# A change to a kernel

A Trainium2 kernel in raw Bass. Each change is traced through the code before it is run; then its result is given, and at the end why.

## The inputs

From the reference program:

~~~python
kernel_name = 'mk_seq_preln_d1_jaxref_r8_d4a0fb'
~~~

The reference program's inputs, by name, type and shape:

~~~text
L0_attn_x: float32 [2, 1024, 128]
L0_attn_Wq: float32 [512, 128]
L0_attn_Wk: float32 [512, 128]
L0_attn_Wv: float32 [1024, 128]
L0_attn_Wg: float32 [1024, 128]
L0_attn_Wo: float32 [128, 1024]
L0_attn_gn_weight: float32 [1024]
L0_attn_gn_bias: float32 [1024]
L0_ffn_centroids: float32 [8, 128]
L0_ffn_ln_g: float32 [8, 128]
L0_ffn_ln_b: float32 [8, 128]
L0_ffn_W1: float32 [8, 128, 512]
L0_ffn_b1: float32 [8, 512]
L0_ffn_W2: float32 [8, 512, 128]
L0_ffn_b2: float32 [8, 128]
~~~

## The kernel

This version passes the check below. Parts that the changes do not touch are left out, as marked.

~~~python
from contextlib import ExitStack
import numpy as np
import concourse.bass as bass
from concourse import mybir
F32 = mybir.dt.float32
F32R = mybir.dt.float32r
I32 = mybir.dt.int32
U32 = mybir.dt.uint32
ALU = mybir.AluOpType
ACT = mybir.ActivationFunctionType
AX = mybir.AxisListType
ds = bass.ds
P = 128
B, T, HID = 2, 1024, 128
H, D, V = 8, 64, 128
NC = T // P
HP = H // 2
E, F = 8, 512
FC = F // P
EPS = 1e-5
NTOK = B * T
NT = NTOK // P
# ... lines 23 to 28 stand in the diff
def _col(n):
    global _at
    _at += n
    return slice(_at - n, _at)
C_ID = _col(P)
# ... lines 34 to 38 left out
C_MASK = _col(P)
# ... lines 40 to 46 left out
C_ONES = _col(P)
# ... lines 48 to 76 left out
def preln_retention_moe_kernel(nc, x_in, wqkvg_in, wo_in, gn_in, cen_in, lng_in, lnb_in,
                               w1_in, b1_in, w2_in, b2_in, const_in, out):
    ctx = ExitStack()
    with ctx:
        def sb(name, shape, dt=F32):
            return ctx.enter_context(nc.sbuf_tensor(name, shape, dt))
        def sem(name):
            return ctx.enter_context(nc.semaphore(name))
        bucket = nc.dram_tensor("bucket", (ROWS, ROW), F32, kind="Internal").ap()
        cst = sb("cst", [P, C_ALL])
        x_all = sb("x_all", [P, B, NC, HID])
# ... lines 88 to 108 left out
        prob = sb("prob", [P, B, 2, 512])
# ... lines 110 to 113 left out
        x2 = sb("x2", [P, B, HID])
        z2 = sb("z2", [P, B, HID])
        x2T = sb("x2T", [P, B, P])
        rows = sb("rows", [P, B, ROW])
# ... lines 118 to 124 left out
        st_z = small[:, 112:124].rearrange("p (g s) -> p g s", g=B)
        var_z, mean_z, rs_z, rs2_z, pool_z, nb_z = [small[:, 124 + 2 * k:126 + 2 * k] for k in range(6)]
        tmp_z = [small[:, 136 + 2 * k:138 + 2 * k] for k in range(3)]
        eps_x = small[:, 142:158]
        st_u = sb("st_u", [P, B, H, 6])
        ve_u, rs_u, mean_u, nb_u = [small[:, 158 + 16 * k:174 + 16 * k].rearrange("p (b h) -> p b h", b=B) for k in range(4)]
        tmp_u = [small[:, 222 + 8 * k:230 + 8 * k] for k in range(3)]
        bankA, bankB, bankC, bankD = [ctx.enter_context(nc.psum_tensor(f"bank{c}", [P, 512], F32)) for c in "ABCD"]
        ring = [bankA, bankD, bankB, bankC]
        bankU = [[ctx.enter_context(nc.psum_tensor(f"bankU{b}{par}", [P, 512], F32)) for par in range(2)] for b in range(B)]
        route = sb("route", [P, 128])
        best, first = [route[:, 2 * k:2 * k + 2] for k in range(2)]
        eq, chosen, before, placed = [route[:, 16 + 16 * k:32 + 16 * k].rearrange("p (b e) -> p b e", b=B) for k in range(4)]
# ... lines 138 to 161 left out
        mask_t = cst[:, C_MASK].unsqueeze(1).broadcast_to([P, HP, P])
# ... lines 163 to 174 left out
        wo_in_sem = sem("wo_in_sem")
        w1_in_sem = sem("w1_in_sem")
        w2_in_sem = sem("w2_in_sem")
        b_in = [sem("b1_in_sem"), sem("b2_in_sem")]
        w_hi_done, w_lo_done = sem("w_hi_done"), sem("w_lo_done")
        x_var, x_rstd, x_nb = sem("x_var"), sem("x_rstd"), sem("x_nb")
        xn_done = sem("xn_done")
        xT_mm, xT_hi_done, xT_lo_done = sem("xT_mm"), sem("xT_hi_done"), sem("xT_lo_done")
        g_mm, sg_done = sem("g_mm"), sem("sg_done")
        qk_mm, rot_mul, rot_add = sem("qk_mm"), sem("rot_mul"), sem("rot_add")
        v_mm, v_low_done, v_high_done = sem("v_mm"), sem("v_low_done"), sem("v_high_done")
# ... lines 186 to 191 stand in the diff
        z_var, z_rstd, z_nb, z2_done, rn_done, rs_done = (sem(n) for n in ("z_var", "z_rstd", "z_nb", "z2_done", "rn_done", "rs_done"))
        cen_mm, cen_done = sem("cen_mm"), sem("cen_done")
        x2T_mm, x2T_done, lg_mm, lg_done = sem("x2T_mm"), sem("x2T_done"), sem("lg_mm"), sem("lg_done")
        filled = sem("filled")
        fill_in = [sem(f"fill_in{n}") for n in range(NC)]
        pay_out = [sem(f"pay_out{b}") for b in range(B)]
        dve = sem("dve_chain")
        pool_init, pool_chain = sem("pool_init"), sem("pool_chain")
        chosen_done, rank_mm, rank_read, to_row_done, id_done = (
            sem(n) for n in ("chosen_done", "rank_mm", "rank_read", "to_row_done", "id_done"))
        plan_done = sem("plan_done")
# ... lines 203 to 257 left out
        def _(pool):
            chain = {"base": 0, "n": 0}
            def link(ins):
                chain["n"] += 1
                ins.then_inc(pool_chain, 1)
                pool.wait_ge(pool_chain, chain["base"] + chain["n"])
# ... lines 264 to 269 left out
            def rstd(out_ap, in_ap):
                return pool.tensor_tensor(out_ap, in_ap, half_row[:, 0:in_ap.shape[1]], ALU.pow)
            def rstd_heads(n, b):
                pool.wait_ge(u_var, 2 * n + b + 1)
                link(rstd(rs_u[:, b, :], ve_u[:, b, :]))
                pool.tensor_tensor(nb_u[:, b, :], mean_u[:, b, :], rs_u[:, b, :], ALU.mult).then_inc(u_rstd, 1)
            def rotate(n, i):
                pool.wait_ge(rot_mul, 4 * n + i + 1)
                pool.tensor_tensor(rotated(n, i), rotated(n, i), rot_sin[:, i % 2, :], ALU.add).then_inc(rot_add, 1)
            def gate(n, j):
                pool.wait_ge(za_done, 4 * n + j + 1)
                y = yT[:, 2 * j:2 * j + 2, :].rearrange("p h n -> p (h n)")
                pool.tensor_tensor(y, y, sg[:, ds(n % 2, 1), 2 * j:2 * j + 2, :].rearrange("p a h n -> p (a h n)"),
                                   ALU.mult).then_inc(y_done, 1)
            def name_rows(n):
                pool.tensor_copy(rows[:, :, 2 * HID:2 * HID + 1].rearrange("p b c -> p (b c)").bitcast(U32),
                                 cst[:, C_TOK][:, ds(n * B, B)]).then_inc(id_done, 1)
            def rows_ready(n):
                pool.wait_ge(to_row_done, n + 1)
                pool.wait_ge(rn_done, n + 1)
                pool.wait_ge(rs_done, n + 1)
                pool.wait_ge(id_done, n + 1)
            def to_bucket():
                for b in range(B):
# ... lines 294 to 336 stand in the diff
                pool.tensor_tensor(nb_x[:, c], mean_x[:, c], rs_x[:, c], ALU.mult).then_inc(x_nb, 1)
            rstd_x(0, slice(0, 2 * B))
# ... lines 339 to 362 stand in the diff
                pool.indirect_dma_start(out=out.rearrange("b t d -> (b t) d"), in_=eout[:, k % RING, :], in_offset=None,
                                        out_offset=bass.IndirectOffsetOnAxis(
                                            ap=erow[:, k % LOADS, 2 * HID:2 * HID + 1].bitcast(U32), axis=0),
                                        bounds_check=last_token, oob_is_err=False).then_inc(e_out[k % RING], 16)
# ... lines 367 to 369 left out
        def _(act):
            def normalise_x(n):
# ... lines 372 to 375 left out
                for b in range(B):
                    a = act.activation(xn[:, b, :], x_all[:, b, ds(n, 1), :].rearrange("p a d -> p (a d)"), ACT.Identity,
                                       scale=rs_x[:, ds(n * B + b, 1)], bias=nb_x[:, ds(n * B + b, 1)])
                a.then_inc(xn_done, 1)
# ... lines 380 to 391 stand in the diff
                    if prev2:
                        act.wait_ge(y_done, 4 * n - 7 + j)
                    act.activation(sg[:, ds(n % 2, 1), 2 * j:2 * j + 2, :].rearrange("p a h n -> p (a h n)"),
                                   ring[j][:, :], ACT.Silu).then_inc(sg_done, 1)
            def weigh_heads(n, j):
                act.wait_ge(zT_mm, 4 * n + 1 + j)
                for h in (2 * j, 2 * j + 1):
                    a = act.activation(yT[:, h, :], bankU[j // 2][j % 2][:, (h % 2) * 256:(h % 2) * 256 + 256], ACT.Identity,
                                       scale=gn[:, 0, h:h + 1], bias=gn[:, 1, h:h + 1])
                a.then_inc(za_done, 1)
            def copy_x2(n, bank):
                act.wait_ge(x2T_mm, n + 1)
                act.activation(x2T[:, :, :].rearrange("p b t -> p (b t)"), bank[:, 0:B * P], ACT.Copy).then_inc(x2T_done, 1)
            def copy_logits(n, bank):
                act.wait_ge(lg_mm, n + 1)
                act.activation(logit[:, :, :].rearrange("p b e -> p (b e)"), bank[:, 256:256 + B * E], ACT.Copy).then_inc(lg_done, 1)
            def copy_v(n, i, done):
                act.wait_ge(v_mm, 4 * n + i + 1)
                act.activation(v_sb[:, i // 2, 512 * (i % 2):512 * (i % 2) + 512], ring[i][:, :], ACT.Copy).then_inc(done, 1)
            def copy_qk(n):
# ... lines 412 to 445 stand in the diff
                if i == 0:
                    normalise_x(0)
                elif i == 1:
                    x_high(0)
            normalise_x(1)
            open_gate(0, False)
            for i in range(4):
                copy_v(0, i, v_low_done if i < 2 else v_high_done)
            x_high(1)
# ... lines 455 to 467 stand in the diff
            def fetch_weights(k):
                j = k % RING
                e = act.value_load(expert_i[0:1, k:k + 1], min_val=0, max_val=E - 1)
                act.activation(w1_cur[:, j % 2, :], w1[:, ds(e * F, F)], ACT.Copy)
                act.activation(b1_cur[:, j, :], b1[:, ds(e * FC, FC)], ACT.Copy).then_inc(w1_done, 1)
# ... lines 473 to 482 left out
        def _(pe):
# ... lines 484 to 487 left out
            def x_turn(n):
                pe.wait_ge(xn_done, n + 1)
                for b in range(B):
                    mm = pe.transpose(bankU[0][1][:, b * P:(b + 1) * P], xn[:, b, :], ident)
                mm.then_inc(xT_mm, 1)
            def project_qk(n, free, values):
                pe.wait_ge(xT_lo_done, n + 1)
                for i in range(4):
                    pe.wait_ge(free, values[i])
                    s = slice(1024 + 512 * (i % 2), 1536 + 512 * (i % 2))
                    split3(ring[i][:, :], xT_hi[:, i // 2, :], xT_lo[:, i // 2, :], w_hi[:, s], w_lo[:, s]).then_inc(qk_mm, 1)
            def project_g(n, prev3):
                pe.wait_ge(xT_lo_done, n + 1)
                for j in range(4):
# ... lines 502 to 505 left out
                    for c in (2 * j, 2 * j + 1):
                        s = slice(c * P, (c + 1) * P)
                        mm = split3(ring[j][:, (c % 2) * 256:(c % 2) * 256 + 256], w_hi[:, s], w_lo[:, s],
                                    xT_hi[:, :, :].rearrange("p b t -> p (b t)"), xT_lo[:, :, :].rearrange("p b t -> p (b t)"))
                    mm.then_inc(g_mm, 1)
            def project_v(n, prev2, prev):
                for i in range(4):
                    if not prev:
                        pe.wait_ge(rot_mul, 4 * n + i + 1)
                    elif i == 0:
                        if prev2:
                            pe.wait_ge(x2_done, n - 1)
                        else:
                            pe.wait_ge(sg_done, 4 * n + 1)
                    elif i >= 2:
                        pe.wait_ge(st_done, 2 * n - 3 + i)
                    else:
                        pe.wait_ge(sg_done, 4 * n + 2)
                    s = slice(2048 + 512 * (i % 2), 2560 + 512 * (i % 2))
# ... lines 525 to 530 stand in the diff
                    if j == 1 and has_x:
                        pe.wait_ge(xT_lo_done, n + 3)
                    for h in (2 * j, 2 * j + 1):
                        for b in range(B):
                            c = (h % 2) * 256 + b * P
                            mm = pe.transpose(bankU[j // 2][j % 2][:, c:c + P], z[:, b, h * V:(h + 1) * V], ident)
                    mm.then_inc(zT_mm, 1)
            def turn_qk(n, odd):
                for i in range(4):
                    pe.wait_ge(rot_add, 4 * n + i + 1)
                    pe.wait_ge(v_low_done if i < 2 else v_high_done, 2 * n + i % 2 + 1)
                    for p in range(HP):
                        mm = pe.transpose(ring[i][:, p * P:(p + 1) * P], rotated_at(odd, i)[:, p * P:(p + 1) * P], ident)
                    mm.then_inc(qkT_mm, 1)
            def rank_tokens(n, bank):
                pe.wait_ge(chosen_done, n + 1)
                o = bank[:, 0:B * E]
                pe.matmul(o, cst[:, C_TRI], chosen.rearrange("p b e -> p (b e)"), start=True, stop=False)
                pe.matmul(o, cst[:, C_ONES], before.rearrange("p b e -> p (b e)"), start=False, stop=True).then_inc(rank_mm, 1)
            def scores(n, b):
                pe.wait_ge(qkT_done, 4 * n + 2 * b + 2)
                for h in range(H):
                    par, p = h % 2, h // 2
                    q = qkT[par * D:(par + 1) * D, 2 * b, p * P:(p + 1) * P]
                    k = qkT[par * D:(par + 1) * D, 2 * b + 1, p * P:(p + 1) * P]
                    mm = pe.matmul(ring[2 * b + par][:, p * P:(p + 1) * P], k, q, start=True, stop=True)
# ... lines 557 to 566 stand in the diff
                                       start=(h == 0), stop=(h == H - 1))
                return mm
            def project_out(n):
                pe.wait_ge(y_done, 4 * n + 4)
                for b in range(B):
                    for h in range(H):
                        mm = pe.matmul(bankA[:, b * HID:(b + 1) * HID], yT[:, h, b * P:(b + 1) * P], wo[:, h, :],
                                       start=(h == 0), stop=(h == H - 1))
                mm.then_inc(wo_mm, 1)
            def retain(n, b, prev):
                pe.wait_ge(sc_done, 4 * n + 2 * b + 2)
# ... lines 578 to 586 left out
                for p in range(HP):
                    for par in range(2):
                        h = 2 * p + par
                        mm = pe.matmul(bankU[b][par][:, p * V:(p + 1) * V], prob[:, b, par, p * P:(p + 1) * P],
                                       v_sb[:, b, h * V:(h + 1) * V], start=not prev, stop=True, skip_group_check=True)
                mm.then_inc(u_mm, 1)
            def update_state(n, b, odd):
                pe.wait_ge(sg_done, 4 * n + 7 + b)
                for h in range(H):
                    par, p = h % 2, h // 2
                    mm = pe.matmul([bankB, bankC][b][par * D:(par + 1) * D, p * V:(p + 1) * V],
                                   rotated_at(odd, 2 * b + 1)[:, h * D:(h + 1) * D], v_sb[:, b, h * V:(h + 1) * V], start=True, stop=True)
                mm.then_inc(st_mm, 1)
            def turn_x2(n, bank):
                pe.wait_ge(x2_done, n + 1)
                for b in range(B):
                    mm = pe.transpose(bank[:, b * P:(b + 1) * P], x2[:, b, :], ident)
                mm.then_inc(x2T_mm, 1)
            def logits(n, bank):
                pe.wait_ge(x2T_done, n + 1)
# ... lines 607 to 673 stand in the diff
            project_g(0, False)
            pe.wait_ge(w_lo_done, 2)
            project_qk(0, sg_done, [1, 2, 3, 4])
            pe.wait_ge(w_lo_done, 3)
# ... lines 678 to 696 stand in the diff
                mm = pe.matmul(bankC[:, 0:E], cst[:, C_ONES], a[:, B - 1, :], start=(i == 0), stop=(i == 1))
            mm.then_inc(totals_mm, 1)
            pe.wait_ge(rank_read, NC)
            def turn_rows(k):
# ... lines 701 to 703 left out
                pe.transpose([bankA, bankB][k % 2][:, 0:P], erow[:, k % LOADS, HID:2 * HID], ident).then_inc(ezT_mm, 1)
            def first_layer(k):
# ... lines 706 to 709 left out
                for c in range(FC):
                    mm = pe.matmul(bankU[0][k % 2][:, c * P:(c + 1) * P], w1_cur[:, k % 2, c * P:(c + 1) * P], exT[:, k % 2, :],
                                   start=True, stop=True)
                mm.then_inc(h_mm, 1)
            def second_layer(k):
# ... lines 715 to 720 left out
                for c in range(FC):
                    if last:
                        pe.wait_ge(hid_part, c + 1)
                    mm = pe.matmul(bankU[1][k % 2][:, 0:HID], hidT[:, k % 2, c, :], w2_cur[:, k % RING, c * HID:(c + 1) * HID],
# ... lines 725 to 736 left out
        def _(eng):
            chain = {"base": 0, "n": 0}
            def link(ins):
                chain["n"] += 1
                ins.then_inc(dve, 1)
                eng.wait_ge(dve, chain["base"] + chain["n"])
            def merge_stats(st, mean, tmp):
                eng.tensor_tensor(tmp[0], st[:, :, 1], st[:, :, 4], ALU.subtract)
                eng.tensor_tensor(tmp[1], st[:, :, 2], st[:, :, 5], ALU.add)
                link(eng.tensor_tensor(tmp[2], st[:, :, 1], st[:, :, 4], ALU.add))
                eng.tensor_scalar(mean, tmp[2], -0.5, None, ALU.mult)
                link(eng.tensor_tensor(tmp[0], tmp[0], tmp[0], ALU.mult))
                link(eng.scalar_tensor_tensor(out=tmp[1], in0=tmp[0], scalar=P / 4.0, in1=tmp[1], op0=ALU.mult, op1=ALU.add))
# ... lines 750 to 753 left out
            def rotate(n, i):
# ... lines 755 to 766 left out
                eng.tensor_tensor(rot_sin[:, i % 2, :].rearrange("p (h s d) -> p h s d", h=H, s=2), src[:, :, ::-1, :], sin,
                                  ALU.mult).then_inc(rot_mul, 1)
            def head_stats(n, b):
                eng.wait_ge(u_mm, 2 * n + b + 1)
                for h in range(H):
                    ins = eng.bn_stats(st_u[:, b, h, :], bankU[b][h % 2][:, (h // 2) * V:(h // 2 + 1) * V])
                link(ins)
                merge_stats(st_u[:, b, :, :], mean_u[:, b, :], tmp_u)
                eng.scalar_tensor_tensor(out=ve_u[:, b, :], in0=tmp_u[1], scalar=1.0 / V,
                                         in1=eps_t[:, ds(n, 1), :].rearrange("p a h -> p (a h)"),
                                         op0=ALU.mult, op1=ALU.add).then_inc(u_var, 1)
            def gate(n, j):
# ... lines 779 to 784 stand in the diff
                if has_prev:
                    ins = eng.tensor_tensor(state[:, b, :], bank[:, :], state[:, b, :], ALU.add)
                else:
                    ins = eng.tensor_copy(state[:, b, :], bank[:, :])
                ins.then_inc(st_done, 1)
            def copy_v(n, i):
                eng.wait_ge(v_mm, 4 * n + i + 1)
                eng.tensor_copy(v_sb[:, 0, 512 * i:512 * i + 512], ring[i][:, :]).then_inc(v_low_done, 1)
            def per_token(ap, n):
                return ap.unsqueeze(2).broadcast_to([P, B, n])
            def place_tokens(n, bank):
                eng.wait_ge(rank_mm, n + 1)
                eng.tensor_tensor(placed, bank[:, 0:B * E].rearrange("p (b e) -> p b e", b=B), chosen,
                                  ALU.mult).then_inc(rank_read, 1)
                eng.wait_ge(rank_read, n + 1)
                with nc.allow_low_precision(reason="a sum of whole numbers below 2 ** 24, one of them not zero"):
                    eng.tensor_reduce(to_row[:, :], placed, AX.X, ALU.add).then_inc(to_row_done, 1)
            def choose(n):
                eng.wait_ge(lg_done, n + 1)
                link(eng.tensor_tensor(before[:, 0, :], before[:, 1, :], chosen[:, 1, :], ALU.add))
                link(eng.tensor_reduce(best, logit[:, :, :], AX.X, ALU.max))
                link(eng.tensor_tensor(eq, logit[:, :, :], per_token(best, E), ALU.is_ge))
                link(eng.tensor_tensor(eq, eq, cst[:, C_FIRST].unsqueeze(1).broadcast_to([P, B, E]), ALU.mult))
                link(eng.tensor_reduce(first, eq, AX.X, ALU.max))
# ... lines 809 to 876 stand in the diff
                    for b in range(B):
                        ins = eng.bn_stats(st_x[:, n * B + b, :], x_all[:, b, n, :])
                link(ins)
                c = slice(n0 * B, n1 * B)
                merge_stats(st_x[:, c, :], mean_x[:, c], [t[:, c] for t in tmp_x])
                eng.tensor_scalar(ve_x[:, c], tmp_x[1][:, c], 1.0 / P, EPS, ALU.mult, ALU.add).then_inc(x_var, 1)
# ... lines 883 to 892 left out
            eng.wait_ge(c_in[1], 16)
            eng.tensor_copy(before[:, 1, :], cst[:, C_BASE])
            for i in range(4):
                rotate(0, i)
# ... lines 897 to 919 stand in the diff
            link(eng.tensor_reduce(ntile, over, AX.X, ALU.add))
            link(eng.tensor_tensor_scan(tile_end, ntile, zero8, 0.0, ALU.add, ALU.add))
            link(eng.tensor_tensor(below, tile_end.unsqueeze(1).broadcast_to([1, SLOTS, E]),
                                   cst[0:1, C_SLOT].unsqueeze(2).broadcast_to([1, SLOTS, E]), ALU.is_le))
            eng.tensor_tensor(below2, below[:, :, 0:E - 1], ntile[:, 0:E - 1].unsqueeze(1).broadcast_to([1, SLOTS, E - 1]), ALU.mult)
# ... lines 925 to 976 left out
    ins = {
        "x": c(a(L0_attn_x)),
        "wqkvg": c(np.concatenate([a(w) for w in (L0_attn_Wg, L0_attn_Wq, L0_attn_Wk, L0_attn_Wv)], 0).T),
        "wo": c(a(L0_attn_Wo).reshape(HID, H, V).transpose(2, 1, 0)),
        "gn": c(np.stack([a(L0_attn_gn_weight), a(L0_attn_gn_bias)]).reshape(2, H, V).transpose(2, 0, 1)),
        "cen": c(a(L0_ffn_centroids).T),
# ... lines 983 to 996 left out
~~~

## The check

Each version is built for the chip and then run in the instruction-level simulator with its race detector on. The run must end, and the outputs must be finite and agree with the reference within bounds. A version can fail by a data race, a semaphore race, a deadlock, NaN or inf, wrong values, a read of memory that it has not written, or a refusal by the build. The simulator fills memory that was never written with NaN and refuses most reads of bytes that still belong to an earlier tile.

## Change 1, to the kernel above

~~~diff
--- before.py
+++ after.py
@@ -23,6 +23,7 @@
 SLOTS = NT + E - 1
 RING = 4
 LOADS = 8
+ACT_HEADS = 5
 ROW = 2 * HID + 8
 ROWS = E * NTOK + (SLOTS - NT) * P
 _at = 0
@@ -186,6 +187,7 @@
         qkT_mm, qkT_done = sem("qkT_mm"), sem("qkT_done")
         sc_mm, sc_done = sem("sc_mm"), sem("sc_done")
         u_mm, u_var, u_rstd, z_done = sem("u_mm"), sem("u_var"), sem("u_rstd"), sem("z_done")
+        z_dve = sem("z_dve")
         st_mm, st_done = sem("st_mm"), sem("st_done")
         zT_mm, za_done, y_done, y_dve = sem("zT_mm"), sem("za_done"), sem("y_done"), sem("y_dve")
         wo_mm, x2_done = sem("wo_mm"), sem("x2_done")
@@ -294,43 +296,58 @@
                     pool.indirect_dma_start(out=bucket, in_=rows[:, b, :], in_offset=None,
                                             out_offset=bass.IndirectOffsetOnAxis(ap=to_row[:, b:b + 1], axis=0),
                                             bounds_check=last_row, oob_is_err=False).then_inc(pay_out[b], 16)
-            def step(n, prev2, prev, cur, next1, next2):
+            def rstd_tokens(n):
+                pool.wait_ge(z_var, n + 1)
+                rstd(rs_z, tmp_z[2]).then_inc(z_rstd, 1)
+                pool.wait_ge(z_rstd, 2 * n + 1)
+                link(pool.tensor_tensor(pool_z, rs_z, rs_z, ALU.mult))
+                link(pool.tensor_tensor(pool_z, pool_z, var_z, ALU.mult))
+                link(pool.tensor_tensor(pool_z, pool_z, eps_x[:, 0:B], ALU.add))
+                rstd(rs2_z, pool_z).then_inc(z_rstd, 1)
+            def add_rows(n, stored):
+                if stored:
+                    for b in range(B):
+                        pool.wait_ge(pay_out[b], 16 * n)
+                name_rows(n)
+                pool.wait_ge(z2_done, n + 1)
+                pool.tensor_tensor(rows[:, :, 0:HID], x2[:, :, :], z2[:, :, :], ALU.add).then_inc(rs_done, 1)
+            def step(n, prev2, prev):
                 if prev:
                     gate(n - 1, 0)
-                    if cur:
-                        gate(n - 1, 1)
-                if next1:
-                    for i in range(4):
-                        rotate(n + 1, i)
+                    gate(n - 1, 1)
+                for i in range(4):
+                    rotate(n + 1, i)
                 if prev:
                     gate(n - 1, 2)
-                if prev2 and (next1 or not cur):
-                    rows_ready(n - 2)
-                if prev and cur:
+                    if prev2:
+                        rows_ready(n - 2)
                     gate(n - 1, 3)
-                if prev2 and (next1 or not cur):
+                if prev2:
                     to_bucket()
-                if cur:
-                    rstd_heads(n, 0)
-                    if prev2 and not next1:
-                        rows_ready(n - 2)
-                    rstd_heads(n, 1)
-                if prev2 and cur and not next1:
-                    to_bucket()
-                if prev:
-                    pool.wait_ge(z_var, n)
-                    rstd(rs_z, tmp_z[2]).then_inc(z_rstd, 1)
-                    pool.wait_ge(z_rstd, 2 * n - 1)
-                    link(pool.tensor_tensor(pool_z, rs_z, rs_z, ALU.mult))
-                    link(pool.tensor_tensor(pool_z, pool_z, var_z, ALU.mult))
-                    link(pool.tensor_tensor(pool_z, pool_z, eps_x[:, 0:B], ALU.add))
-                    rstd(rs2_z, pool_z).then_inc(z_rstd, 1)
-                    if prev2:
-                        for b in range(B):
-                            pool.wait_ge(pay_out[b], 16 * n - 16)
-                    name_rows(n - 1)
-                    pool.wait_ge(z2_done, n)
-                    pool.tensor_tensor(rows[:, :, 0:HID], x2[:, :, :], z2[:, :, :], ALU.add).then_inc(rs_done, 1)
+                rstd_heads(n, 0)
+                rstd_heads(n, 1)
+                if prev:
+                    rstd_tokens(n - 1)
+                    add_rows(n - 1, prev2)
+            def last_step():
+                n = NC - 1
+                for j in range(4):
+                    gate(n - 1, j)
+                rstd_heads(n, 0)
+                rstd_heads(n, 1)
+                rows_ready(n - 2)
+                to_bucket()
+                rstd_tokens(n - 1)
+                add_rows(n - 1, True)
+                gate(n, 2)
+                pool.wait_ge(fill_in[n - 1], 16)
+                rows_ready(n - 1)
+                to_bucket()
+                rstd_tokens(n)
+                add_rows(n, True)
+                pool.wait_ge(fill_in[n], 32)
+                rows_ready(n)
+                to_bucket()
             def rstd_x(i, c):
                 pool.wait_ge(x_var, i + 1)
                 link(rstd(rs_x[:, c], ve_x[:, c]))
@@ -339,24 +356,19 @@
             for i in range(4):
                 rotate(0, i)
             rstd_x(1, slice(2 * B, NT))
-            step(0, False, False, True, True, True)
-            step(1, False, True, True, True, True)
+            step(0, False, False)
+            step(1, False, True)
             for n in range(NC - 2):
                 pool.wait_ge(fill_in[n], 16)
             links = 3 + 2
             base = chain["n"]
             with pool.Fori(2, NC - 2) as n:
                 chain.update(base=(n - 2) * links + base, n=0)
-                step(n, True, True, True, True, True)
+                step(n, True, True)
                 assert chain["n"] == links, chain["n"]
             chain.update(base=(NC - 4) * links + base, n=0)
-            step(NC - 2, True, True, True, True, False)
-            step(NC - 1, True, True, True, False, False)
-            pool.wait_ge(fill_in[NC - 2], 16)
-            step(NC, True, True, False, False, False)
-            pool.wait_ge(fill_in[NC - 1], 32)
-            rows_ready(NC - 1)
-            to_bucket()
+            step(NC - 2, True, True)
+            last_step()
             for k in range(SLOTS):
                 pool.wait_ge(eo_done, k + 1)
                 pool.wait_ge(e_in[k % LOADS], 16 * (k // LOADS + 1))
@@ -380,12 +392,12 @@
             def x_high(n):
                 act.wait_ge(xT_mm, n + 1)
                 act.activation(xT_hi[:, :, :].rearrange("p b t -> p (b t)"), bankU[0][1][:, 0:B * P], ACT.Copy).then_inc(xT_hi_done, 1)
-            def normalise_heads(n, b):
+            def normalise_heads(n, b, heads):
                 act.wait_ge(u_rstd, 2 * n + b + 1)
-                for h in range(H):
+                for h in heads:
                     a = act.activation(z[:, b, h * V:(h + 1) * V], bankU[b][h % 2][:, (h // 2) * V:(h // 2 + 1) * V], ACT.Identity,
                                        scale=rs_u[:, b, h:h + 1], bias=nb_u[:, b, h:h + 1])
-                a.then_inc(z_done, 1)
+                return a
             def open_gate(n, prev2):
                 for j in range(4):
                     act.wait_ge(g_mm, 4 * n + j + 1)
@@ -412,34 +424,37 @@
                 for i in range(4):
                     act.wait_ge(qkT_mm, 4 * n + i + 1)
                     act.activation(qkT[:, i, :], ring[i][:, :], ACT.Copy).then_inc(qkT_done, 1)
-            def step(n, prev2, prev, cur, next1, next2):
+            def step(n, prev, next2):
                 if prev:
                     for j in range(4):
                         weigh_heads(n - 1, j)
-                        if j == 1 and not cur:
-                            copy_logits(n - 2, bankB)
-                if next1:
-                    open_gate(n + 1, prev)
+                open_gate(n + 1, prev)
                 if next2:
                     normalise_x(n + 2)
-                if cur:
-                    normalise_heads(n, 0)
-                    normalise_heads(n, 1)
-                if next1:
-                    copy_v(n + 1, 2, v_high_done)
-                    copy_v(n + 1, 3, v_high_done)
-                if prev and next1:
+                normalise_heads(n, 0, range(H)).then_inc(z_done, 1)
+                normalise_heads(n, 1, range(HP))
+                if prev:
                     copy_x2(n - 1, bankU[0][0])
+                normalise_heads(n, 1, range(HP, H)).then_inc(z_done, 1)
+                copy_v(n + 1, 2, v_high_done)
+                copy_v(n + 1, 3, v_high_done)
                 if next2:
                     x_high(n + 2)
-                if next1:
-                    copy_qk(n + 1)
-                if prev and next1:
+                if prev:
                     copy_logits(n - 1, bankU[0][0])
-                if not next1:
-                    copy_x2(n - 1, bankB)
-                if not cur:
-                    copy_logits(n - 1, bankB)
+                copy_qk(n + 1)
+            def last_step():
+                n = NC - 1
+                for j in range(4):
+                    weigh_heads(n - 1, j)
+                normalise_heads(n, 0, range(H)).then_inc(z_done, 1)
+                copy_x2(n - 1, bankB)
+                normalise_heads(n, 1, range(ACT_HEADS)).then_inc(z_done, 1)
+                copy_logits(n - 1, bankB)
+                for j in range(4):
+                    weigh_heads(n, j)
+                copy_x2(n, bankB)
+                copy_logits(n, bankB)
             for i in range(3):
                 act.wait_ge(w_in[i], 16)
                 act.activation(w_hi[:, 1024 * i:1024 * i + 1024], w_raw[:, 1024 * i:1024 * i + 1024], ACT.Copy).then_inc(w_hi_done, 1)
@@ -455,13 +470,12 @@
             copy_qk(0)
             act.wait_ge(x_nb, 2)
             act.wait_ge(small_in, 64)
-            step(0, False, False, True, True, True)
-            step(1, False, True, True, True, True)
+            step(0, False, True)
+            step(1, True, True)
             with act.Fori(2, NC - 2) as n:
-                step(n, True, True, True, True, True)
-            step(NC - 2, True, True, True, True, False)
-            step(NC - 1, True, True, True, False, False)
-            step(NC, True, True, False, False, False)
+                step(n, True, True)
+            step(NC - 2, True, False)
+            last_step()
             act.wait_ge(plan_done, 1)
             for w in (w1_in_sem, w2_in_sem, b_in[0]):
                 act.wait_ge(w, 16)
@@ -525,6 +539,8 @@
                     split3(ring[i][:, :], xT_hi[:, i // 2, :], xT_lo[:, i // 2, :], w_hi[:, s], w_lo[:, s]).then_inc(v_mm, 1)
             def turn_z(n, logits_read, has_x):
                 pe.wait_ge(z_done, 2 * n + 2)
+                if isinstance(n, int) and n == NC - 1:
+                    pe.wait_ge(z_dve, 1)
                 for j in range(4):
                     if j == 0 and logits_read is not None:
                         pe.wait_ge(lg_done, logits_read)
@@ -557,10 +573,10 @@
                     if h >= H - 2:
                         mm.then_inc(sc_mm, 1)
             def project_out_pair(n, j):
-                if j % 2 == 0:
-                    pe.wait_ge(y_done, 4 * n + j // 2 + 1)
+                if j == 2:
+                    pe.wait_ge(y_done, 4 * n + 1)
                 else:
-                    pe.wait_ge(y_dve, j // 2 + 1)
+                    pe.wait_ge(y_dve, min(j, 2) + 1)
                 for h in (2 * j, 2 * j + 1):
                     for b in range(B):
                         mm = pe.matmul([bankC, bankU[0][0]][b][:, 0:HID], yT[:, h, b * P:(b + 1) * P], wo[:, h, :],
@@ -607,67 +623,56 @@
                 for b in range(B):
                     mm = pe.matmul(bank[:, 256 + b * E:256 + (b + 1) * E], x2T[:, b, :], centred[:, :], start=True, stop=True)
                 mm.then_inc(lg_mm, 1)
-            def step(n, odd, prev2, prev, cur, next1, next2):
-                if cur:
-                    scores(n, 0)
-                    scores(n, 1)
-                if prev:
-                    turn_z(n - 1, (n - 1 if cur else n - 2) if prev2 else None, next1)
-                if next1:
-                    project_qk(n + 1, sc_done, [4 * n + i + 1 for i in range(4)])
-                if not cur:
-                    logits(n - 2, bankB)
-                    pe.wait_ge(rank_read, n - 2)
-                    project_out_pair(n - 1, 0)
-                    project_out_pair(n - 1, 1)
-                if cur and not next1:
-                    retain(n, 0, prev)
+            def step(n, odd, prev2, prev, next2):
+                scores(n, 0)
+                scores(n, 1)
+                if prev:
+                    turn_z(n - 1, n - 1 if prev2 else None, True)
+                project_qk(n + 1, sc_done, [4 * n + i + 1 for i in range(4)])
                 if prev2:
-                    if next1:
-                        pe.wait_ge(rot_mul, 4 * n + 5)
-                        rank_tokens(n - 2, bankA)
-                    elif cur:
-                        pe.wait_ge(sc_done, 4 * n + 4)
-                        rank_tokens(n - 2, bankC)
-                    else:
-                        pe.wait_ge(x2_done, n - 1)
-                        rank_tokens(n - 2, bankA)
-                if next1:
-                    retain(n, 0, prev)
-                if next1:
-                    project_g(n + 1, prev2)
-                if cur:
-                    retain(n, 1, prev)
-                if prev and cur:
-                    if next1:
-                        pe.wait_ge(sg_done, 4 * n + 5)
-                    else:
-                        pe.wait_ge(sc_done, 4 * n + 1)
+                    pe.wait_ge(rot_mul, 4 * n + 5)
+                    rank_tokens(n - 2, bankA)
+                retain(n, 0, prev)
+                project_g(n + 1, prev2)
+                retain(n, 1, prev)
+                if prev:
+                    pe.wait_ge(sg_done, 4 * n + 5)
                     project_out(n - 1)
-                if not cur:
-                    project_out_pair(n - 1, 2)
-                    project_out_pair(n - 1, 3).then_inc(wo_mm, 1)
-                if next1:
-                    update_state(n, 0, odd)
-                    update_state(n, 1, odd)
-                    project_v(n + 1, prev, True)
-                    if prev:
-                        pe.wait_ge(z_done, 2 * n + 1)
-                        turn_x2(n - 1, bankU[0][0])
-                elif cur:
-                    pe.wait_ge(sc_done, 4 * n + 3)
-                    turn_x2(n - 1, bankB)
-                else:
-                    pe.wait_ge(lg_done, n - 1)
-                    turn_x2(n - 1, bankB)
-                    logits(n - 1, bankB)
+                update_state(n, 0, odd)
+                update_state(n, 1, odd)
+                if prev:
+                    pe.wait_ge(z_done, 2 * n + 1)
+                    turn_x2(n - 1, bankU[0][0])
+                project_v(n + 1, prev, True)
+                if prev:
+                    logits(n - 1, bankU[0][0])
                 if next2:
                     pe.wait_ge(z_done, 2 * n + 1)
                     x_turn(n + 2)
-                if next1:
-                    turn_qk(n + 1, 1 - odd)
-                if next1 and prev:
-                    logits(n - 1, bankU[0][0])
+                turn_qk(n + 1, 1 - odd)
+            def last_step():
+                n = NC - 1
+                scores(n, 0)
+                scores(n, 1)
+                turn_z(n - 1, n - 1, False)
+                retain(n, 0, True)
+                pe.wait_ge(sc_done, 4 * n + 4)
+                rank_tokens(n - 2, bankC)
+                retain(n, 1, True)
+                pe.wait_ge(sc_done, 4 * n + 1)
+                project_out(n - 1)
+                pe.wait_ge(sc_done, 4 * n + 3)
+                turn_x2(n - 1, bankB)
+                logits(n - 1, bankB)
+                turn_z(n, n - 1, False)
+                rank_tokens(n - 1, bankA)
+                pe.wait_ge(rank_read, n - 1)
+                for j in range(4):
+                    mm = project_out_pair(n, j)
+                mm.then_inc(wo_mm, 1)
+                pe.wait_ge(lg_done, n)
+                turn_x2(n, bankB)
+                logits(n, bankB)
             pe.wait_ge(id_in, 16)
             x_turn(0)
             pe.wait_ge(w_lo_done, 1)
@@ -678,19 +683,18 @@
             project_v(0, False, False)
             x_turn(1)
             turn_qk(0, 0)
-            step(0, 0, False, False, True, True, True)
+            step(0, 0, False, False, True)
             pe.wait_ge(c_in[1], 16)
             pe.wait_ge(small_in, 64)
             pe.matmul(bankU[0][0][:, 256:256 + E], cst[:, C_ONES], cen[:, :], start=True, stop=True).then_inc(cen_mm, 1)
             pe.wait_ge(wo_in_sem, 16)
             pe.wait_ge(cen_done, 1)
-            step(1, 1, False, True, True, True, True)
+            step(1, 1, False, True, True)
             with pe.Fori(1, NC // 2 - 1) as m:
                 for odd in range(2):
-                    step(2 * m + odd, odd, True, True, True, True, True)
-            step(NC - 2, 0, True, True, True, True, False)
-            step(NC - 1, 1, True, True, True, False, False)
-            step(NC, 0, True, True, False, False, False)
+                    step(2 * m + odd, odd, True, True, True)
+            step(NC - 2, 0, True, True, False)
+            last_step()
             pe.wait_ge(x2_done, NC)
             rank_tokens(NC - 1, bankA)
             for i, a in enumerate((before, chosen)):
@@ -779,6 +783,12 @@
                 eng.wait_ge(za_done, 4 * n + j + 1)
                 y = yT[:, 2 * j:2 * j + 2, :].rearrange("p h n -> p (h n)")
                 eng.tensor_tensor(y, y, sg[:, n % 2, 2 * j:2 * j + 2, :].rearrange("p h n -> p (h n)"), ALU.mult).then_inc(y_dve, 1)
+            def normalise_heads(n, b, heads):
+                eng.wait_ge(u_rstd, 2 * n + b + 1)
+                for h in heads:
+                    ins = eng.tensor_scalar(z[:, b, h * V:(h + 1) * V], bankU[b][h % 2][:, (h // 2) * V:(h // 2 + 1) * V],
+                                            rs_u[:, b, h:h + 1], nb_u[:, b, h:h + 1], ALU.mult, ALU.add)
+                ins.then_inc(z_dve, 1)
             def state_add(n, b, has_prev):
                 eng.wait_ge(st_mm, 2 * n + b + 1)
                 bank = [bankB, bankC][b]
@@ -809,68 +819,87 @@
                 link(eng.tensor_tensor(chosen, eq, per_token(first, E), ALU.is_equal))
                 eng.tensor_tensor(before[:, 1, :], before[:, 0, :], chosen[:, 0, :], ALU.add).then_inc(chosen_done, 1)
                 eng.wait_ge(chosen_done, n + 1)
-            def step(n, prev2, prev, cur, next1, next2):
-                if cur:
-                    for i in range(4):
-                        eng.wait_ge(sc_mm, 4 * n + i + 1)
-                        eng.tensor_tensor(prob[:, i // 2, i % 2, :].rearrange("p (h n) -> p h n", h=HP),
-                                          ring[i][:, :].rearrange("p (h n) -> p h n", h=HP), mask_t, ALU.mult).then_inc(sc_done, 1)
-                if not cur:
-                    gate(n - 1, 1)
+            def mask_scores(n):
+                for i in range(4):
+                    eng.wait_ge(sc_mm, 4 * n + i + 1)
+                    eng.tensor_tensor(prob[:, i // 2, i % 2, :].rearrange("p (h n) -> p h n", h=HP),
+                                      ring[i][:, :].rearrange("p (h n) -> p h n", h=HP), mask_t, ALU.mult).then_inc(sc_done, 1)
+            def token_stats(n):
+                eng.wait_ge(x2_done, n + 1)
+                for b in range(B):
+                    ins = eng.bn_stats(st_z[:, b, :], x2[:, b, :])
+                link(ins)
+                merge_stats(st_z, mean_z, tmp_z)
+                eng.tensor_scalar(var_z, tmp_z[1], 1.0 / P, None, ALU.mult)
+                eng.tensor_scalar(tmp_z[2], tmp_z[1], 1.0 / P, EPS, ALU.mult, ALU.add).then_inc(z_var, 1)
+            def add_residual(n):
+                eng.wait_ge(wo_mm, n + 1)
+                eng.tensor_tensor(x2[:, :, :], x_all[:, :, ds(n, 1), :].rearrange("p b a d -> p b (a d)"),
+                                  bankA[:, 0:B * HID].rearrange("p (b d) -> p b d", b=B), ALU.add).then_inc(x2_done, 1)
+            def add_last_residual(n):
+                eng.wait_ge(wo_mm, n + 1)
+                for b in range(B):
+                    ins = eng.tensor_tensor(x2[:, b, :], x_all[:, b, n, :], [bankC, bankU[0][0]][b][:, 0:HID], ALU.add)
+                ins.then_inc(x2_done, 1)
+            def normalise_tokens(n):
+                eng.wait_ge(z_rstd, 2 * n + 1)
+                for b in range(B):
+                    ins = eng.tensor_scalar(z2[:, b, :], x2[:, b, :], mean_z[:, b:b + 1], rs_z[:, b:b + 1], ALU.add, ALU.mult)
+                ins.then_inc(z2_done, 1)
+            def scale_rows(n, stored):
+                eng.wait_ge(z2_done, n + 1)
+                if stored:
+                    for b in range(B):
+                        eng.wait_ge(pay_out[b], 16 * n)
+                eng.wait_ge(z_rstd, 2 * n + 2)
+                for b in range(B):
+                    ins = eng.tensor_scalar(rows[:, b, HID:2 * HID], z2[:, b, :], rs2_z[:, b:b + 1], None, ALU.mult)
+                ins.then_inc(rn_done, 1)
+            def step(n, prev2, prev, next2):
+                mask_scores(n)
+                for i in range(4):
+                    rotate(n + 1, i)
                 if prev2:
-                    choose(n - 2)
-                if not cur:
-                    gate(n - 1, 3)
-                if next1:
-                    for i in range(4):
-                        rotate(n + 1, i)
-                if prev2 and (next1 or not cur):
                     place_tokens(n - 2, bankA)
-                if cur:
-                    head_stats(n, 0)
-                    head_stats(n, 1)
-                if cur and not next1:
-                    place_tokens(n - 2, bankC)
-                if prev:
-                    eng.wait_ge(wo_mm, n)
-                    if cur:
-                        eng.tensor_tensor(x2[:, :, :], x_all[:, :, ds(n - 1, 1), :].rearrange("p b a d -> p b (a d)"),
-                                          bankA[:, 0:B * HID].rearrange("p (b d) -> p b d", b=B), ALU.add).then_inc(x2_done, 1)
-                    else:
-                        for b in range(B):
-                            ins = eng.tensor_tensor(x2[:, b, :], x_all[:, b, n - 1, :], [bankC, bankU[0][0]][b][:, 0:HID], ALU.add)
-                        ins.then_inc(x2_done, 1)
-                    eng.wait_ge(x2_done, n)
-                    for b in range(B):
-                        ins = eng.bn_stats(st_z[:, b, :], x2[:, b, :])
-                    link(ins)
-                    merge_stats(st_z, mean_z, tmp_z)
-                    eng.tensor_scalar(var_z, tmp_z[1], 1.0 / P, None, ALU.mult)
-                    eng.tensor_scalar(tmp_z[2], tmp_z[1], 1.0 / P, EPS, ALU.mult, ALU.add).then_inc(z_var, 1)
-                if next1:
-                    state_add(n, 0, prev)
-                    state_add(n, 1, prev)
-                if not cur:
-                    choose(n - 1)
-                if prev:
-                    eng.wait_ge(z_rstd, 2 * n - 1)
-                    for b in range(B):
-                        ins = eng.tensor_scalar(z2[:, b, :], x2[:, b, :], mean_z[:, b:b + 1], rs_z[:, b:b + 1], ALU.add, ALU.mult)
-                    ins.then_inc(z2_done, 1)
-                    eng.wait_ge(z2_done, n)
-                if next1:
-                    copy_v(n + 1, 0)
-                    copy_v(n + 1, 1)
-                if prev:
-                    if prev2:
-                        for b in range(B):
-                            eng.wait_ge(pay_out[b], 16 * n - 16)
-                    eng.wait_ge(z_rstd, 2 * n)
-                    for b in range(B):
-                        ins = eng.tensor_scalar(rows[:, b, HID:2 * HID], z2[:, b, :], rs2_z[:, b:b + 1], None, ALU.mult)
-                    ins.then_inc(rn_done, 1)
+                head_stats(n, 0)
+                head_stats(n, 1)
+                if prev:
+                    add_residual(n - 1)
+                    token_stats(n - 1)
+                state_add(n, 0, prev)
+                state_add(n, 1, prev)
+                if prev:
+                    normalise_tokens(n - 1)
+                copy_v(n + 1, 0)
+                copy_v(n + 1, 1)
+                if prev:
+                    scale_rows(n - 1, prev2)
                 if next2:
                     x_low(n + 2)
+                if prev:
+                    choose(n - 1)
+            def last_step():
+                n = NC - 1
+                mask_scores(n)
+                head_stats(n, 0)
+                head_stats(n, 1)
+                place_tokens(n - 2, bankC)
+                add_residual(n - 1)
+                token_stats(n - 1)
+                normalise_heads(n, 1, range(ACT_HEADS, H))
+                choose(n - 1)
+                gate(n, 0)
+                normalise_tokens(n - 1)
+                gate(n, 1)
+                place_tokens(n - 1, bankA)
+                scale_rows(n - 1, True)
+                gate(n, 3)
+                add_last_residual(n)
+                token_stats(n)
+                choose(n)
+                normalise_tokens(n)
+                scale_rows(n, True)
+                place_tokens(n, bankA)
             def x_stats(i, n0, n1):
                 eng.wait_ge(x_in_sem[i], 16 * B)
                 for n in range(n0, n1):
@@ -897,23 +926,21 @@
             x_stats(1, 2, NC)
             x_low(1)
             eng.wait_ge(k_in[0], 32)
-            step(0, False, False, True, True, True)
+            step(0, False, False, True)
             eng.wait_ge(cen_mm, 1)
             eng.scalar_tensor_tensor(out=centred[:, :], in0=bankU[0][0][:, 256:256 + E], scalar=-1.0 / HID, in1=cen[:, :],
                                      op0=ALU.mult, op1=ALU.add).then_inc(cen_done, 1)
             eng.wait_ge(k_in[1], 32)
-            step(1, False, True, True, True, True)
+            step(1, False, True, True)
             links = 4 + 2 * 4 + 6
             base = chain["n"]
             with eng.Fori(2, NC - 2) as n:
                 chain.update(base=(n - 2) * links + base, n=0)
-                step(n, True, True, True, True, True)
+                step(n, True, True, True)
                 assert chain["n"] == links, chain["n"]
             chain.update(base=(NC - 4) * links + base, n=0)
-            step(NC - 2, True, True, True, True, False)
-            step(NC - 1, True, True, True, False, False)
-            step(NC, True, True, False, False, False)
-            place_tokens(NC - 1, bankA)
+            step(NC - 2, True, True, False)
+            last_step()
             eng.wait_ge(totals_mm, 1)
             link(eng.tensor_tensor(over, bankC[0:1, 0:E].unsqueeze(2).broadcast_to([1, E, NT]),
                                    cst[0:1, C_STEP].rearrange("p (e j) -> p e j", e=E), ALU.is_gt))
~~~

### Trace

1. Hunks in order.
- `ACT_HEADS = 5` and semaphore `z_dve` are new.
- Pool: `step` loses its flags cur, next1 and next2; `rstd_tokens`, `add_rows` and `last_step` are new. They touch rs_z, rows, pay_out and fill_in.
- ACT: `normalise_heads` takes a head range; `copy_x2` moves between the two halves of batch 1; `copy_logits` moves before `copy_qk`; `last_step` is new.
- PE: `turn_z` waits on z_dve for n = 7; `project_out_pair` moves j = 0 from y_done to y_dve and changes the values that the other j wait for; `turn_x2` moves before `project_v`, and `logits` before `x_turn`; `last_step` is new.
- DVE: `normalise_heads` is new; the step is split into helpers; `choose(n - 1)` ends each step; `last_step` is new.

2. Steady step, middle trip n = 4. PE: `project_out(3)`, `update_state`, z_done >= 9, `turn_x2(3)` into bankU[0][0], `project_v(5)`, `logits(3)`. ACT gives z_done 9 after batch 0, does four heads of batch 1, then waits x2T_mm >= 4. DVE supplies x2_done 4 after wo_mm 4, and PE issued that matmul earlier. No cycle appears. bankU[0][0] has been read by `head_stats(4, 0)` and by ACT before z_done 9, so the overwrite is ordered.

3. Logits, same trip. PE waits x2T_done >= 4, which ACT gives before copy_v. ACT then takes v_mm, x_high (needs x_turn, issued after logits) and lg_mm 4. DVE does `x_low(6)`, then `choose(3)` on lg_done 4. `turn_z(4)` in step 5 waits lg_done >= 4, so columns 256 and up have been read. Progress holds. logit is overwritten only after lg_mm 4, which follows x2_done 4, which DVE issues after the earlier `choose(2)`, whose last increment it waits on.

4. First trips. Step 0 has no choose. Step 1 runs `choose(0)` after `before[:, 1, :]` was copied and k_in[1] >= 32 was met. The initial write of chosen is in lines left out. The loop still has six links in choose, so `links` of 18 is unchanged in makeup; Pool keeps 2 + 3 = 5.

5. Head split, n = 7. DVE writes z for batch 1, heads 5 to 7. Could `turn_z(6)` still be reading z? DVE has passed `wo_mm >= 7`, and `project_out(6)` follows `turn_z(6)` on PE, where matmuls complete in order. The reads are over. `turn_z(7)` waits z_done >= 16 and z_dve >= 1, both reachable: u_rstd 16 comes from Pool's `rstd_heads(7, 1)`. The arithmetic matches too, x * rs + nb, with one PSUM tensor input and SBUF scalars, which is legal.

6. The same split as bank accesses. ACT heads 0 to 4 read bankU[1][0] and bankU[1][1]. DVE heads 5, 6, 7 read bankU[1][1], [0], [1]. Both engines wait only `u_rstd >= 16`. ACT first waits x2T_mm 7, which follows x2_done 7; DVE first finishes `token_stats(6)`. Nothing orders one set of reads after the other, and both cover all 128 partitions. The Trainium skill's PSUM page states that ScalarE and VectorE reads of one bank and quadrant at once raise PSUM_COLLISION, reads against reads included. This is a bank conflict open on the printed lines.

7. project_out_pair(7, j). DVE gates j = 0, 1, 3 give y_dve 1, 2, 3; `min(j, 2) + 1` yields 1, 2, 3. Pool gates j = 2, giving y_done 29 = 4*7 + 1. Before that Pool gave 28. Counts agree. bankC was read by `place_tokens(5, bankC)`; PE waits rank_read >= 6. bankU[0][0] was read by `weigh_heads(7, 0)` before y_dve 1.

8. x2 at the tail. `add_last_residual(7)` waits wo_mm 8, which needs y_done 29, issued by Pool after `add_rows(6)`. Do Pool's cores order those by themselves? Core k handles its own partitions in order, and gate covers all 128, so its completion follows each core's earlier share. That closes x2 and z2. bankB: `turn_x2(7)` waits lg_done 7.

9. bankA at the tail. `rank_tokens(6, bankA)` waits chosen_done 7; `choose(6)` follows `add_residual(6)`, whose completion DVE awaited through x2_done 7. `rank_tokens(7, bankA)` waits x2_done 8 and chosen_done 8, after `place_tokens(6)` waited its own rank_read.

10. to_row. The indirect DMA in `to_bucket` takes `ap=to_row[:, b:b + 1]`. Who protects it from the next `tensor_reduce(to_row...)`? In a steady step n, `place_tokens(n - 2)` follows the previous step's `scale_rows(n - 2)`, which waited `pay_out >= 16 * (n - 2)`, covering rows through n - 3. For n = 4 that is 32, both earlier transfers. Guarded.

11. In `last_step` DVE runs `normalise_tokens(6)`, `gate(7, 1)`, `place_tokens(n - 1, bankA)` and only then `scale_rows(n - 1, True)`, where `pay_out >= 96` stands. The sixth transfer (rows 5, value 96) is issued by Pool after `rows_ready(5)`. DVE's `z_rstd >= 13` shows that Pool has gone past the issue, since `rstd_tokens(6)` follows `to_bucket()`. It does not show completion. The other waits before the write, rank_mm 7 and za_done 30, lead back to PE and ACT, neither of which waits pay_out. So to_row is rewritten with an indirect DMA that names it possibly outstanding. The ordering stated by the skill's DMA page for a kernel author is the full completion semaphore. Whether the detector treats the offsets as read at descriptor generation on Pool is not settled by printed lines; if so, z_rstd might cover this.

12. The final `place_tokens(7)` follows `scale_rows(7, True)` with pay_out >= 112, the seventh transfer. That one is guarded. Pool's seventh `to_bucket` needs to_row_done 7, given before DVE's wait on 112, so the tail has no cycle. rows is rewritten by DVE and Pool only after pay_out waits of 96 and then 112.

13. Weighing. Values and counts agree and no deadlock was found. Two accesses lack an order: to_row rewritten before pay_out 96, and ACT with DVE in the bankU[1] banks. By program position the bankU[1] overlap comes first, and the to_row write follows shortly after. Both belong to the same class. The doubt is whether the detector counts read against read, and how it attributes offset reads. The forecast leans to a data race.

Verdict before the run: it fails with a data race (chance of passing: 42 in 100).

### Result

The version failed with a data race.

~~~text
PsumBankConflict: PSUM bank conflict (core 0): DVE READ(bankU11) and the earlier Activation READ(bankU11) both use PSUM bank 7, partitions 0-31, and nothing orders them: the earlier instruction is Activation instruction #302 and engine DVE is only synchronized with Activation instructions through #289.
Prior Instruction I-1261 : ACT Activation out=[dt.float32@z_set+1408:[[2048, 128], [1, 128]]] in=[dt.float32@bankU11_set+128:[[512, 128], [1, 128]], dt.float32@small_set+217:[[256, 128], [1, 1]], dt.float32@small_set+185:[[256, 128], [1, 1]], 0] func=ActivationFunctionType.Identity 
Current Instruction I-4359 : DVE TensorScalarPtr wait:S[u_rstd]>=16 out=[dt.float32@z_set+1664:[[2048, 128], [1, 128]]] in=[dt.float32@bankU11_set+256:[[512, 128], [1, 128]], dt.float32@small_set+187:[[256, 128], [1, 1]], dt.float32@small_set+219:[[256, 128], [1, 1]]] op0=AluOpType.mult reverse0=False op1=AluOpType.add reverse1=False apply_transpose=False is_tensor_scalar_addr=False is_scalar_tensor_tensor=False is_tensor_tensor_scan=False negate_second_output=False 
~~~

## Trying a fix

Step 6 found it: Activation I-1261 reads bankU11 for head 3, DVE I-4359 reads it for head 5 after only `u_rstd` >= 16. A split by head parity gives each engine its own bank. Step 11's early `to_row` write moves behind its `pay_out` wait too.

~~~diff
--- before.py
+++ after.py
@@ -24,5 +24,5 @@
 RING = 4
 LOADS = 8
-ACT_HEADS = 5
+ACT_HEADS = range(0, H, 2)
 ROW = 2 * HID + 8
 ROWS = E * NTOK + (SLOTS - NT) * P
@@ -450,5 +450,5 @@
                 normalise_heads(n, 0, range(H)).then_inc(z_done, 1)
                 copy_x2(n - 1, bankB)
-                normalise_heads(n, 1, range(ACT_HEADS)).then_inc(z_done, 1)
+                normalise_heads(n, 1, ACT_HEADS).then_inc(z_done, 1)
                 copy_logits(n - 1, bankB)
                 for j in range(4):
@@ -887,11 +887,11 @@
                 add_residual(n - 1)
                 token_stats(n - 1)
-                normalise_heads(n, 1, range(ACT_HEADS, H))
+                normalise_heads(n, 1, range(1, H, 2))
                 choose(n - 1)
                 gate(n, 0)
                 normalise_tokens(n - 1)
                 gate(n, 1)
+                scale_rows(n - 1, True)
                 place_tokens(n - 1, bankA)
-                scale_rows(n - 1, True)
                 gate(n, 3)
                 add_last_residual(n)
~~~

Batch 1 even heads stay in bankU10 on ACT and odd heads in bankU11 on DVE, and `turn_z(7)` still waits for both. All eight heads are written once and no count changes. `scale_rows(6)` needs `pay_out` 96 and `z_rstd` 14, which Pool supplies without waiting for `to_row_done` 7, so the swap closes no cycle. The remaining risk is another tail conflict hidden behind this message, or one resting on a left-out wait. Chance of passing: 84 in 100.

The patched version passed the check.

The patched version passed, which confirms that a split by parity ends the bank conflict; it was not run on a chip. The patch cures the fault and adds no wait for it. It gives up the 5 to 3 split: ACT and DVE now take four heads each. The swap behind `scale_rows(n - 1, True)` was not tested alone, so the run does not prove that it was needed; it delays `place_tokens(6)` until after `pay_out` 96 and `z_rstd` 14.

## Why change 1 failed

The deciding rule is in the message and on the skill's PSUM page: two engines may not use one bank and quadrant at once, reads against reads included, even at disjoint columns. Before the change ACT did every normalising read, and its queue is in order. Per that page, a chip whose reads overlap raises `PSUM_COLLISION` and mostly returns wrong data.

The trace in hindsight. Step 6 decided the case, and it holds.

The result settles one doubt of step 13: the detector does count read against read. It leaves open how the offset reads of step 11 are treated. In the patched version `scale_rows(n - 1, True)` waits `pay_out[b]` >= 16*6 = 96 before `place_tokens(n - 1, bankA)` rewrites `to_row`, so that write no longer depends on the answer. Whether the check would have reported it was not run.

Step 4 noted that the first write of `chosen` is left out; the finding does not rest on it.

To carry over. When a loop over PSUM tiles is split between two engines, write out each engine's bank and quadrants per index. Where both reach one bank and quadrant, split along the bank index or order the accesses with a semaphore; disjoint columns and reads on both sides do not make unordered accesses safe.
